# A change to a kernel

A Trainium2 kernel in raw Bass. Each change is traced through the code before it is run; then its result is given, and at the end why.

## The inputs

The reference program's inputs, by name, type and shape:

~~~text
x: float32 [3125, 256]
src: int32 [53125]
dst: int32 [53125]
edge_attr_64: float32 [53125, 64]
edge_type_16: int32 [53125]
edge_weight: float32 [53125]
L0_gnn_W1: float32 [256, 256]
L0_gnn_b1: float32 [256]
L0_gnn_W2: float32 [256, 256]
L0_gnn_b2: float32 [256]
L1_gnn_relvectors: float32 [16, 256]
L1_gnn_w_ih: float32 [768, 256]
L1_gnn_w_hh: float32 [768, 256]
L1_gnn_b_ih: float32 [768]
L1_gnn_b_hh: float32 [768]
L2_gnn_ln_g: float32 [256]
L2_gnn_ln_b: float32 [256]
L2_gnn_Wq: float32 [256, 256]
L2_gnn_bq: float32 [256]
L2_gnn_Wk: float32 [256, 256]
L2_gnn_bk: float32 [256]
L2_gnn_Wv: float32 [256, 256]
L2_gnn_bv: float32 [256]
L2_gnn_Wo: float32 [256, 256]
L2_gnn_bo: float32 [256]
L2_gnn_Wdk: float32 [256, 64]
L2_gnn_bdk: float32 [256]
L2_gnn_Wdv: float32 [256, 64]
L2_gnn_bdv: float32 [256]
L3_gnn_W: float32 [256, 256]
L3_gnn_b: float32 [256]
~~~

## The kernel

This version passes the check below. Parts that the changes do not touch are left out, as marked.

~~~python
from contextlib import ExitStack
import numpy as np
import concourse.bass as bass
import concourse.mybir as mybir
F32 = mybir.dt.float32
F16 = mybir.dt.float16
BF16 = mybir.dt.bfloat16
I32 = mybir.dt.int32
ALU = mybir.AluOpType
ACT = mybir.ActivationFunctionType
AX = mybir.AxisListType
P = 128
NODES = 3125
EDGES = 53125
D = 256
HALF = D // P
ATTR = 64
RELS = 16
NODE_TILES = -(-NODES // P)
NODES_P = NODE_TILES * P
EDGE_TILES = -(-EDGES // P)
EDGES_P = EDGE_TILES * P
NO_NODE = 4095
SEL_J = 4
SEL_P = EDGE_TILES // SEL_J
BUILD_W = 8
# ... lines 27 to 31 left out
BUILD_GROUPS = BUILD_BATCHES * BATCH_GROUPS
BUILD_STEPS = BUILD_GROUPS * BUILD_GROUP
BUILD_COLS = NODE_TILES * BUILD_W
SLOT_COLS = 256
REGION_COLS = (BUILD_GROUP + 2) * SLOT_COLS
ADJ_COLS = NODES_P + BUILD_GROUP * BUILD_W
BASE_BITS = 9
BASE_PACK = 1 << BASE_BITS
HIST_BITS = 5
HIST_PACK = 1 << HIST_BITS
EDGE_STEPS = EDGE_TILES + NODE_TILES - 1
CHUNK = 400
CHUNKS = NODES_P // CHUNK
RESTORED = 2
# ... lines 46 to 53 stand in the diff
class Chain:
    def __init__(self, engine, sem):
        self.engine, self.sem, self.n = engine, sem, 0
    def __call__(self, instruction):
        self.n += 1
        instruction.then_inc(self.sem, 1)
        self.engine.wait_ge(self.sem, self.n)
class Scope:
    def __init__(self, nc, name):
        self.nc, self.name, self.stack, self.semaphores = nc, name, ExitStack(), []
# ... lines 64 to 71 left out
    def sb(self, name, shape, dt=F32):
        return self.stack.enter_context(self.nc.sbuf_tensor(f"{self.name}_{name}", list(shape), dt))
    def ps(self, name, shape, dt=F32):
        return self.stack.enter_context(self.nc.psum_tensor(f"{self.name}_{name}", list(shape), dt))
    def sem(self, name):
        self.semaphores.append(self.nc.alloc_semaphore(name=f"{self.name}_{name}"))
        return self.semaphores[-1]
    def sems(self, name, n):
        return [self.sem(f"{name}{k}") for k in range(n)]
    def block(self):
        return self.stack.enter_context(self.nc.Block())
def prepare(nc, io, keep):
# ... lines 84 to 90 left out
    ROWS = EDGE_STEPS // SEL_J
    with Scope(nc, "prep") as sc:
# ... lines 93 to 96 left out
        wts, held_wts, angle, cut = (sc.sb(n, by_edge) for n in ("wts", "held_wts", "angle", "cut"))
# ... lines 98 to 121 left out
        rows = sc.sb("rows", [ROWS, SEL_J, P], F16)
# ... lines 123 to 135 left out
        counts = sc.sb("counts", [P, NODE_TILES * RELS])
# ... lines 137 to 139 left out
        sums = sc.ps("sums", [P, 8, 512])
        scale = PowerScale(sc, keep["x_scale"][:, :], sums[:, 3, :])
# ... lines 142 to 149 left out
        block = sc.block()
# ... lines 151 to 376 left out
        def _(pe):
# ... lines 378 to 396 left out
            for b in range(SEL_J):
                for j in range(SEL_J):
                    last = nc.tensor.matmul(sums[0:ROWS, 7, b * P:(b + 1) * P], pick_e[:, j, b * ROWS:(b + 1) * ROWS],
# ... lines 400 to 414 left out
            with pe.Fori(0, 5) as i:
                _, at = nc.values_load_multi_w_load_instructions(
# ... lines 417 to 424 left out
                for slot in range(2):
                    pe.wait_ge(hots, i * 4 + slot * 2 + 2)
                    pe.sem_inc(tick, 1)
                    for k in range(HIST_BATCH):
                        if k % HIST_GROUP == 0:
                            place_now = place_of(slot, k // HIST_GROUP)
                        last = nc.tensor.matmul(
# ... lines 432 to 434 left out
                    last.then_inc(used, 1)
            pe.wait_ge(used, 10)
            nc.tensor.matmul(hist_ps, zero[:, 0:P], zero[:, :], start=False, stop=True,
                             skip_group_check=True).then_inc(summed, 1)
            pe.wait_ge(moved_b, 2)
            scale.on_tensor(nc, pe, keep["ident"][:, :])
            pe.wait_ge(turned, 1)
            for g in range(turns):
                if g >= 2:
                    pe.wait_ge(turned_out, g - 1)
                for b in range(min(4, NODE_TILES - 4 * g)):
                    t = 4 * g + b
                    last = nc.tensor.transpose(sums[0:RELS, 1 + g % 2, b * P:(b + 1) * P],
                                               counts[:, t * RELS:(t + 1) * RELS], keep["ident"][:, :])
                last.then_inc(turned, 1)
def change_loops(nc, keep, how, looped):
    flat = keep["adj"][:, :, :].rearrange("p t d -> p (t d)")
    most = (NODE_TILES - 1) * (ADJ_COLS + P)
    blocks = flat[:, 0:most].rearrange("p (t d) -> p t d", d=ADJ_COLS + P)[:, :, 0:P]
    ones = keep["ident"][:, :].unsqueeze(1).broadcast_to([P, NODE_TILES - 1, P])
# ... lines 455 to 468 stand in the diff
                         stop=True).then_inc(self.spread, 1)
    def on_vector(self, nc, dve, own):
        dve.wait_ge(self.spread, 1)
        own(nc.vector.reduce_max(self.top[:, :], self.bank[:, 0:P], axis=AX.X))
        own(nc.vector.tensor_scalar(self.top[:, :], self.top[:, :], 2.0 ** -100, None, ALU.max))
        own(nc.vector.tensor_scalar(self.bits[:, :], self.top[:, :].bitcast(I32), 23, None, ALU.logical_shift_right))
        own(nc.vector.tensor_scalar(self.exponent[:, 0:1], self.bits[:, :], -1.0, 268.0, ALU.mult, ALU.add))
        own(nc.vector.tensor_scalar(self.exponent[:, 1:2], self.bits[:, :], 14.0, None, ALU.subtract))
        own(nc.vector.tensor_scalar(self.scales.bitcast(I32), self.exponent[:, :], 23, None, ALU.logical_shift_left))
def build_matrix(nc, io, keep):
    SLOTS = 2
    BATCHES = BUILD_BATCHES
    BODY = 4
    with Scope(nc, "build") as sc:
# ... lines 483 to 486 left out
        part = sc.ps("part", [P, 2, REGION_COLS])
        zeroed, cleared, rows_hot, cols_hot, summed, added, copied, looped, tick = (
            sc.sem(n) for n in ("zeroed", "cleared", "rows_hot", "cols_hot", "summed", "added", "copied",
                                "looped", "tick"))
        flat = part[:, :, :].rearrange("p r c -> p (r c)")
        adj = keep["adj"]
# ... lines 493 to 501 left out
        block = sc.block()
        @block.gpsimd
        def _(pool):
            nc.gpsimd.memset(zero[:, :], 0.0).then_inc(zeroed, 1)
            nc.gpsimd.memset(adj[:, :, 0:BUILD_W], 0.0).then_inc(cleared, 1)
        @block.vector
        def _(dve):
# ... lines 509 to 518 left out
            def add(n, g, columns):
# ... lines 520 to 525 left out
                at = adj[:, :, bass.ds(columns[g], BUILD_W)]
# ... lines 527 to 603 left out
def aggregate(nc, io, keep, name, source, scaled=False, relations=False, save=False, restore=False, scales=None,
              attr_peak=False, attr_split=None):
    SLOTS = 5
    with Scope(nc, name) as sc:
        grow, shrink = (NORMED_SCALE, 1.0 / NORMED_SCALE) if scales is None else (scales[:, 0:1], scales[:, 1:2])
        parts = sc.sb("parts", [P, NODE_TILES, 2, D], F16)
        raw = sc.sb("raw", [P, SLOTS, D])
        staged = sc.sb("staged", [P, HALF, CHUNK])
        ps = sc.ps("sums", [P, 2, HALF, 512])
        if relations:
            counts = sc.sb("counts", [RELS, CHUNK])
            vectors = sc.sb("vectors", [RELS, D])
# ... lines 616 to 618 left out
            attr_seen, chain_sem = sc.sem("attr_seen"), sc.sem("chain")
            attr_scale = PowerScale(sc, keep["attr_scale"][:, :], sc.ps("peak_ps", [P, 512]))
        if attr_split is not None:
            attr_raw, attr_parts = sc.sb("attr_raw", [P, SPLIT_COLS]), keep["attr_parts"]
# ... lines 623 to 625 left out
        prepared, high_done, low_done, summed, out0, out1, free, tick = (
            sc.sem(n) for n in ("prepared", "high_done", "low_done", "summed", "out0",
                                "out1", "free", "tick"))
        stored = sc.sems("stored", HALF)
        saved, restored = sc.sem("saved"), sc.sem("restored")
        block = sc.block()
        adj = keep["adj"]
        rows = source.rearrange("(t p) f -> t p f", p=P)
# ... lines 634 to 820 left out
                attr_scale.on_tensor(nc, pe, keep["ident"][:, :])
SLOTS = 5
ROUNDS = NODE_TILES // SLOTS
def each(engine, i, waits, emit, done, tick=None):
# ... lines 825 to 832 left out
        for to, source, _, _ in loads:
            sp.dma_start(to(k), source(k)).then_inc(loaded[k], 16)
    with sp.Fori(1, ROUNDS) as i:
        for to, source, free, ahead in loads:
# ... lines 837 to 841 left out
class Norm:
    def __init__(self, sc):
        self.stats = sc.sb("stats", [P, SLOTS, 6])
        self.mean_var = sc.sb("mean_var", [P, SLOTS, 2])
        self.spread = sc.sb("spread", [P, SLOTS])
        self.inverse = sc.sb("inverse", [P, SLOTS])
        self.power = sc.sb("power", [P, SLOTS])
        (self.stat_done, self.mean_done, self.spread_done, self.inverse_done, self.power_set,
         self.tick) = (sc.sem(n) for n in ("stat_done", "mean_done", "spread_done", "inverse_done", "power_set",
                                           "norm_tick"))
    def statistics(self, nc, dve, i, between=None):
        each(dve, i, [self.stat_done], lambda k: nc.vector.bn_aggr(self.mean_var[:, k, :], self.stats[:, k, :]),
             self.mean_done, self.tick)
        dve.wait_ge(self.mean_done, i * SLOTS + SLOTS)
        nc.vector.tensor_scalar(self.spread[:, :], self.mean_var[:, :, 1], LN_EPS, None,
                                ALU.add).then_inc(self.spread_done, 1)
        if between is not None:
            between()
        dve.wait_ge(self.inverse_done, i + 1)
    def on_vector(self, nc, dve, i, y, before, out, done, between=None):
        each(dve, i, [before], lambda k: nc.vector.bn_stats(self.stats[:, k, :], y(k)), self.stat_done)
        self.statistics(nc, dve, i, between)
        for k in range(SLOTS):
            nc.vector.tensor_scalar(out(k), y(k), self.mean_var[:, k, 0:1], self.inverse[:, k:k + 1], ALU.subtract,
                                    ALU.mult).then_inc(done, 1)
    def set_power(self, nc, pool):
        nc.gpsimd.memset(self.power[:, :], -0.5).then_inc(self.power_set, 1)
        pool.wait_ge(self.power_set, 1)
    def on_pool(self, nc, pool, i):
        pool.wait_ge(self.spread_done, i + 1)
        nc.gpsimd.tensor_tensor(self.inverse[:, :], self.spread[:, :], self.power[:, :],
                                ALU.pow).then_inc(self.inverse_done, 1)
def round_rows(a, i):
    return a[bass.ds(i * (SLOTS * P), SLOTS * P), :].rearrange("(k p) f -> p k f", p=P)
def finish_rounds(nc, pool, norm, stores, ready, ahead, stored, tick, norm_ahead=False):
# ... lines 877 to 883 left out
        pool.wait_ge(ready, i * SLOTS + SLOTS + ahead)
        pool.sem_inc(tick, 1)
        for dest, what in stores:
            pool.dma_start(round_rows(dest, i), what(i)).then_inc(stored, 16)
    if norm_ahead:
        pool.wait_ge(ready, ROUNDS * SLOTS + ahead)
# ... lines 890 to 895 stand in the diff
    with Scope(nc, name) as sc:
        w = sc.sb("w", [P, HALF, D])
        b = sc.sb("b", [P, D])
        agg = sc.sb("agg", [P, SLOTS, HALF, P])
        y = sc.sb("y", [P, SLOTS, D])
        result = sc.sb("result", [P, NODE_TILES, D])
        ps = sc.ps("ps", [P, SLOTS, 512])
        norm = Norm(sc) if residual is not None else None
        x = keep.get("rows_of_slots") if norm and relu else (sc.sb("x", [P, SLOTS, D]) if norm else None)
        loaded = sc.sems("loaded", SLOTS)
        consts, multiplied, biased, activated, ready, stored, tick = (
            sc.sem(n) for n in ("consts", "multiplied", "biased", "activated", "ready", "stored", "tick"))
        if scales is not None:
            peak_ps = sc.ps("peak_ps", [P, 512])
            scale = PowerScale(sc, scales, peak_ps)
            peaks = sc.sb("peaks", [P, ROUNDS])
            chain_sem, round_peak = sc.sem("chain"), sc.sem("round_peak")
        block = sc.block()
        dinv = lambda i, k: keep["dinv"][:, bass.ds(i * SLOTS + k, 1)]
# ... lines 915 to 919 left out
        def _(sp):
            sp.dma_start(w[:, :, :], weight.rearrange("(h p) n -> p h n", p=P)).then_inc(consts, 16)
            sp.dma_start(b[:, :], bias).then_inc(consts, 16)
            load_slots(sp, loads, loaded)
        @block.tensor
        def _(pe):
            pe.wait_ge(consts, 32)
            with pe.Fori(0, ROUNDS) as i:
                for k in range(SLOTS):
                    pe.wait_ge(loaded[k], i * (16 * len(loads)) + 16 * len(loads))
                    pe.sem_inc(tick, 1)
                    pe.wait_ge(biased, i * SLOTS + k + 1)
                    pe.sem_inc(tick, 1)
                    for h in range(HALF):
                        last = nc.tensor.matmul(ps[:, k, 0:D], agg[:, k, h, :], w[:, h, :], start=(h == 0),
# ... lines 935 to 937 left out
                scale.on_tensor(nc, pe, keep["ident"][:, :])
# ... lines 939 to 969 left out
        def _(pool):
            finish_rounds(nc, pool, norm, [(dest, lambda i: result[:, bass.ds(i * SLOTS, SLOTS), :])], ready, SLOTS,
                          stored, tick)
def gru_update(nc, io, keep):
    PS = 3
# ... lines 975 to 987 left out
        ps = sc.ps("ps", [P, PS, 2, 512])
        norm = Norm(sc)
        result = sc.sb("result", [P, NODE_TILES, D])
        agg_in, rows_in, x_in = sc.sems("agg_in", SLOTS), sc.sems("rows_in", SLOTS), sc.sems("x_in", SLOTS)
# ... lines 992 to 1000 left out
        bias_peak = sc.sb("bias_peak", [2, 1])
        w_scale = sc.sb("w_scale", [P, 2])
        scale = PowerScale(sc, w_scale[:, :], turned_ps[:, 0, :])
        dkv_in, scaled = sc.sem("dkv_in"), sc.sem("scaled")
        block = sc.block()
# ... lines 1006 to 1037 left out
                sp.dma_start(x_in_rows[:, k, :], tile_rows(io["x1"])(k)).then_inc(rows_in[k], 16)
                sp.dma_start(agg[:, k, :, :], agg_tiles(io)(k)).then_inc(agg_in[k], 16)
            for k in range(SLOTS):
                sp.dma_start(x[:, k, :], tile_rows(io["x1"])(k)).then_inc(x_in[k], 16)
# ... lines 1042 to 1046 left out
                                 tile_rows(io["x1"])(i * SLOTS + k)).then_inc(rows_in[k], 16)
# ... lines 1048 to 1053 left out
                    sp.dma_start(x[:, k, :], tile_rows(io["x1"])(i * SLOTS + k)).then_inc(x_in[k], 16)
        @block.tensor
        def _(pe):
            scale.on_tensor(nc, pe, keep["ident"][:, :])
            pe.wait_ge(scaled, 1)
            pe.wait_ge(consts, 64)
            def turn(i, k):
                pe.wait_ge(rows_in[k], i * 16 + 16)
                pe.sem_inc(tick, 1)
                pe.wait_ge(x_ready, i * SLOTS + k + (2 if k == 0 else 1))
                pe.sem_inc(tick, 1)
                for h in range(HALF):
                    last = nc.tensor.transpose(turned_ps[:, k % 2, h * P:(h + 1) * P], x_in_rows[:, k, h * P:(h + 1) * P],
                                               keep["ident"][:, :])
                last.then_inc(turned, 1)
# ... lines 1069 to 1159 left out
        def _(pool):
            finish_rounds(nc, pool, norm, [(io["x2"], lambda i: result[:, bass.ds(i * SLOTS, SLOTS), :])], ready, SLOTS,
                          stored, tick)
def attention_inputs(nc, io, keep):
    with Scope(nc, "qkv") as sc:
# ... lines 1165 to 1174 left out
        scale = PowerScale(sc, keep["q_scale"][:, :], turned_ps[:, 0, :])
        peaks = sc.sb("peaks", [P, ROUNDS])
        chain_sem, round_peak = sc.sem("chain"), sc.sem("round_peak")
        ps = sc.ps("ps", [P, 3, 2, 512])
        norm = Norm(sc)
        loaded, stored = sc.sems("loaded", SLOTS), sc.sem("stored")
        consts, normed, gained, shifted, turned, x_ready, multiplied, ready, tick, cleared = (
            sc.sem(n) for n in ("consts", "normed", "gained", "shifted", "turned", "x_ready", "multiplied", "ready",
                                "tick", "cleared"))
        block = sc.block()
        PS = 3
        @block.sync
        def _(sp):
            sp.dma_start(w[:, :, :], io["w_qkv"].rearrange("(h p) n -> p h n", p=P)).then_inc(consts, 16)
            sp.dma_start(b[:, :], io["b_qkv"]).then_inc(consts, 16)
            sp.dma_start(gain[:, :], io["ln_g"]).then_inc(consts, 16)
            sp.dma_start(shift[:, :], io["ln_b"]).then_inc(consts, 16)
            load_slots(sp, [(lambda k: x[:, k, :], tile_rows(io["x2"]), normed, 0)], loaded)
# ... lines 1193 to 1239 left out
            def turn(i, k):
                pe.wait_ge(shifted, i * SLOTS + k + 1)
                pe.sem_inc(tick, 1)
                pe.wait_ge(x_ready, i * SLOTS + k + (2 if k == 0 else 1))
                pe.sem_inc(tick, 1)
                for h in range(HALF):
                    last = nc.tensor.transpose(turned_ps[:, k % 2, h * P:(h + 1) * P], y[:, k, h * P:(h + 1) * P],
                                               keep["ident"][:, :])
                last.then_inc(turned, 1)
# ... lines 1249 to 1265 left out
            scale.on_tensor(nc, pe, keep["ident"][:, :])
# ... lines 1267 to 1278 left out
        def _(pool):
            nc.gpsimd.memset(keep["total"][:, :, :], 0.0).then_inc(cleared, 1)
            finish_rounds(nc, pool, norm, [(io["kv"], lambda i: result[:, bass.ds(i * SLOTS, SLOTS), :])],
                          ready, SLOTS, stored, tick, norm_ahead=True)
def attention_edges(nc, io, keep):
    G = 4
    U = 2 * G
    BODY = 50
    GROUPS = EDGE_STEPS // G
    LOOPS = -(-GROUPS // BODY)
    RING = 5
    LAST = (LOOPS - 1) * BODY
    TAIL = GROUPS - LAST
    ROUND = 2 * RING
    with Scope(nc, "edges") as outer:
        place = outer.sb("place", [P, EDGE_STEPS], F16)
        cut = outer.sb("cut", [P, EDGE_STEPS])
# ... lines 1296 to 1304 left out
            high_done, low_done, loaded = (sc.sem(n) for n in ("high_done", "low_done", "loaded"))
# ... lines 1306 to 1308 left out
            def _(sp):
                sp.dma_start(src_row[:, :], io["src_row"]).then_inc(loaded, 16)
                sp.dma_start(column[:, :], io["edge_columns"].rearrange("(o s) -> o s", o=1)).then_inc(loaded, 16)
                sp.dma_start(packed[:, :], io["edge_groups"].rearrange("(o s) -> o s", o=1)).then_inc(loaded, 16)
                sp.dma_start(place[:, :], io["edge_places"]).then_inc(loaded, 16)
                sp.dma_start(cut[:, :], io["edge_cuts"]).then_inc(loaded, 16)
                sp.dma_start(same[:, :], io["edge_same"]).then_inc(loaded, 16)
                sp.wait_ge(loaded, 96)
            @block.scalar
            def _(act):
                for at in tiles:
                    nc.scalar.activation(q_parts[:, at, 0, :], keep["q"][:, at, :], ACT.Identity,
                                         scale=keep["q_scale"][:, 0:1]).then_inc(high_done, 1)
            @block.vector
            def _(dve):
                def low(n):
                    at = tiles[n]
                    dve.wait_ge(high_done, n + 1)
                    nc.vector.scalar_tensor_tensor(q_parts[:, at, 1, :], keep["q"][:, at, :], keep["q_scale"][:, 0:1],
                                                   q_parts[:, at, 0, :], ALU.mult, ALU.subtract).then_inc(low_done, 1)
                for n in range(len(tiles)):
                    low(n)
# ... lines 1331 to 1374 left out
                def columns(first, count):
                    return nc.values_load_multi_w_load_instructions(
                        column[0:1, bass.ds(first * G, count * G)], engines=[mybir.EngineType.SP], min_val=0,
                        max_val=EDGES_P - P,
                        skip_runtime_bounds_check_because="the chip counted these tiles itself")[1]
# ... lines 1380 to 1527 left out
                def turn(g, m, value, more=True):
                    gate(g, m)
                    copy_later(g, m - 1, value)
                    mark(g, m)
                    if more:
                        activate(g, m + 1, range(G))
# ... lines 1534 to 1623 left out
def attention_update(nc, io, keep):
    with Scope(nc, "attn") as sc:
# ... lines 1626 to 1632 left out
        ps = sc.ps("ps", [P, SLOTS, 512])
        norm = Norm(sc)
        result = sc.sb("result", [P, NODE_TILES, D])
        s_in, x_in = sc.sems("s_in", SLOTS), sc.sems("x_in", SLOTS)
        stored, restored = sc.sem("stored"), sc.sem("restored")
        consts, turned, s_ready, multiplied, biased, added, ready, tick = (
            sc.sem(n) for n in ("consts", "turned", "s_ready", "multiplied", "biased", "added", "ready", "tick"))
        block = sc.block()
# ... lines 1641 to 1644 left out
                sp.dma_start(keep["adj"][:, tiles, columns], io["adj_copy"][:, tiles, columns]).then_inc(restored, 16)
# ... lines 1646 to 1648 left out
                sp.dma_start(s[:, k, :], tile_rows(io["edge_sum"])(k)).then_inc(s_in[k], 16)
                sp.dma_start(x[:, k, :], tile_rows(io["x2"])(k)).then_inc(x_in[k], 16)
# ... lines 1651 to 1654 left out
                    sp.dma_start(s[:, k, :], tile_rows(io["edge_sum"])(i * SLOTS + k)).then_inc(s_in[k], 16)
# ... lines 1656 to 1658 left out
                    sp.dma_start(x[:, k, :], tile_rows(io["x2"])(i * SLOTS + k)).then_inc(x_in[k], 16)
            sp.wait_ge(restored, 16 * (1 + NODE_TILES - SLOTS))
        @block.tensor
        def _(pe):
# ... lines 1663 to 1672 left out
            with pe.Fori(0, ROUNDS) as i:
                turn(i, 0)
                for k in range(SLOTS):
# ... lines 1676 to 1681 left out
                    for h in range(HALF):
                        last = nc.tensor.matmul(ps[:, k, 0:D], s_t[:, k, h, :], w[:, h, :], start=(h == 0), stop=(h == 1))
                    last.then_inc(multiplied, 1)
        @block.scalar
        def _(act):
            act.sem_inc(s_ready, 2)
            with act.Fori(0, ROUNDS) as i:
                for k in range(SLOTS):
                    act.wait_ge(biased, i * SLOTS + k + 1)
                    act.sem_inc(tick, 1)
                    act.wait_ge(turned, i * SLOTS + k + 1)
                    nc.scalar.activation(s_t[:, k, :, :].rearrange("p h n -> p (h n)"), turned_ps[:, k % 2, 0:D],
                                         ACT.Copy).then_inc(s_ready, 1)
        @block.vector
        def _(dve):
            dve.sem_inc(ready, SLOTS)
            dve.sem_inc(biased, SLOTS)
            dve.wait_ge(consts, 32)
            with dve.Fori(0, ROUNDS) as i:
                each(dve, i, [multiplied, ready], lambda k: nc.vector.tensor_tensor(
                    y[:, k, :], ps[:, k, 0:D], b[:, :], ALU.add), biased)
                for k in range(SLOTS):
                    dve.wait_ge(x_in[k], i * 16 + 16)
                    dve.wait_ge(biased, i * SLOTS + k + 1 + SLOTS)
# ... lines 1706 to 1710 left out
        def _(pool):
            finish_rounds(nc, pool, norm, [(io["x3"], lambda i: result[:, bass.ds(i * SLOTS, SLOTS), :])], ready, SLOTS,
                          stored, tick)
def program(nc, io):
    with Scope(nc, "all") as sc:
        keep = {
            "dinv": sc.sb("dinv", [P, NODE_TILES]),
            "ident": sc.sb("ident", [P, P]),
            "x_scale": sc.sb("x_scale", [P, 2]),
            "z_scale": sc.sb("z_scale", [P, 2]),
            "q_scale": sc.sb("q_scale", [P, 2]),
            "attr_scale": sc.sb("attr_scale", [P, 2]),
# ... lines 1723 to 1725 left out
        with Scope(nc, "first") as held:
            tables = held.sb("tables", [P, 2 * BUILD_STEPS + BUILD_COLS + BUILD_GROUPS])
            halves = tables[:, 0:BUILD_STEPS + BUILD_COLS].bitcast(F16)
            keep["rows"], keep["keys"] = halves[:, 0:BUILD_STEPS], halves[:, BUILD_STEPS:2 * BUILD_STEPS]
            keep["key_of"] = halves[:, 2 * BUILD_STEPS:]
            keep["tables"] = tables
            places = tables[0:1, BUILD_STEPS + BUILD_COLS:].bitcast(I32)
            keep["offset"] = places[:, 0:BUILD_STEPS]
# ... lines 1734 to 1750 stand in the diff
            keep["w_high"], keep["w_low"], keep["bias_parts"] = (
                held.sb(n, [P, 2 * D], F16) for n in ("w_high", "w_low", "bias_parts"))
            keep["bias_row"] = held.sb("bias_row", [P, P], F16)
            keep["d_scale"] = held.sb("d_scale", [P, 1])
            gru_update(nc, io, keep)
            attention_inputs(nc, io, keep)
# ... lines 1757 to 1762 left out
def kernel(**inputs):
# ... lines 1764 to 1785 left out
    def rows(v):
# ... lines 1787 to 1811 left out
    scratch("dst_place", [EDGE_STEPS, P], F16)
    scratch("edge_places", [P, EDGE_STEPS], F16)
    scratch("edge_cuts", [P, EDGE_STEPS])
    scratch("src_row", [P, EDGE_STEPS], I32)
    scratch("edge_columns", [EDGE_STEPS], I32)
    scratch("edge_groups", [EDGE_STEPS // 8], I32)
    scratch("edge_same", [P, EDGE_STEPS // 4])
# ... lines 1819 to 1825 stand in the diff
    program(nc, io)
    r = run_bass_kernel_spmd(nc, [arrays], core_ids=[0])
    return r.results[0]["out"][0:NODES]
~~~

## The check

Each version is built for the chip and then run in the instruction-level simulator with its race detector on. The run must end, and the outputs must be finite and agree with the reference within bounds. A version can fail by a data race, a semaphore race, a deadlock, NaN or inf, wrong values, a read of memory that it has not written, or a refusal by the build. The simulator fills memory that was never written with NaN and refuses most reads of bytes that still belong to an earlier tile. The race detector takes semaphore waits and drains, with what follows from them, as order. Queue order serves between TensorE's matmuls and transposes, except in the row-tile case below; on another engine it does not order a compute instruction's write after an earlier compute instruction's read, whatever the distance. It also counts as data races, when nothing orders them, two engines on one PSUM bank and 32-partition quadrant, reads included; two matmuls from different row tiles of one tiling mode into one bank and quadrant; and two Pool instructions in which different Q7 cores both read or both write the same 16 partitions, the cores being counted from each operand's start partition. A wait on an engine's compute instruction covers its earlier compute instructions. Most reads of SBUF or PSUM bytes last written under another tensor's name are refused, padding included.

## Change 1, to the kernel above

~~~diff
--- before.py
+++ after.py
@@ -46,8 +46,8 @@
 LN_EPS = 1e-5
 PEAK_COLS = 832
 PEAK_PIECES = EDGES_P // 2 // PEAK_COLS
-SPLIT_COLS = 832
-SPLIT_PIECES = 16
+SPLIT_COLS = 416
+SPLIT_PIECES = EDGES_P // 2 // SPLIT_COLS
 GROUP_PACK = 1 << 11
 BIAS_ROW = 32768.0
 NORMED_SCALE = 1024.0
@@ -455,14 +455,14 @@
     nc.vector.tensor_tensor(blocks, blocks, ones, how).then_inc(looped, 1)
     nc.vector.tensor_tensor(flat[:, most:most + P], flat[:, most:most + P], keep["ident"][:, :], how).then_inc(looped, 1)
 class PowerScale:
-    def __init__(self, sc, scales, bank):
+    def __init__(self, sc, scales, bank, tag=""):
         self.scales = scales
         self.bank = bank
-        self.peak = sc.sb("peak", [P, 1])
-        self.top = sc.sb("top", [P, 1])
-        self.bits = sc.sb("bits", [P, 1], I32)
-        self.exponent = sc.sb("exponent", [P, 2], I32)
-        self.peaked, self.spread = sc.sem("peaked"), sc.sem("peak_spread")
+        self.peak = sc.sb(tag + "peak", [P, 1])
+        self.top = sc.sb(tag + "top", [P, 1])
+        self.bits = sc.sb(tag + "bits", [P, 1], I32)
+        self.exponent = sc.sb(tag + "exponent", [P, 2], I32)
+        self.peaked, self.spread = sc.sem(tag + "peaked"), sc.sem(tag + "peak_spread")
     def on_tensor(self, nc, pe, ident):
         pe.wait_ge(self.peaked, 1)
         nc.tensor.matmul(self.bank[:, 0:P], self.peak[:, :].broadcast_to([P, P]), ident, start=True,
@@ -890,6 +890,385 @@
         for dest, what in stores:
             pool.dma_start(round_rows(dest, ROUNDS - 1), what(ROUNDS - 1)).then_inc(stored, 16)
     pool.wait_ge(stored, 16 * len(stores) * ROUNDS)
+CHAIN_TILES = (4, 4, 4, 4, 4, 3, 2)
+CHAIN_FIRST = tuple(sum(CHAIN_TILES[:c]) for c in range(len(CHAIN_TILES)))
+CHAIN_ORDERS = ((0, 1, 2, 3, 4, 5, 6), (1, 0, 2, 3, 4, 5, 6), (0, 2, 1, 3, 4, 5, 6))
+CHAIN_WIDTH = 4 * P
+PEAKS_AT = (6, 6, 6, 6, 4, 4, 0)
+SPLITS_AT = (5, 5, 5, 5, 5, 4, 3)
+def layers(nc, io, keep):
+    CHUNKS_IN = len(CHAIN_TILES)
+    PASSES = len(CHAIN_ORDERS)
+    STEPS = [(p, c) for p in range(PASSES) for c in CHAIN_ORDERS[p]]
+    TURN = 4
+    with Scope(nc, "layers") as sc:
+        held = sc.sb("held", [P, NODE_TILES, D])
+        staged = sc.sb("staged", [P, HALF, CHAIN_WIDTH])
+        y = sc.sb("y", [P, 4, D])
+        w = [sc.sb(f"w{p}", [P, HALF, D]) for p in range(2)]
+        b = [sc.sb(f"b{p}", [P, D]) for p in range(2)]
+        dz = sc.sb("dz", [P, NODE_TILES])
+        stats = sc.sb("stats", [P, 4, 6])
+        mean_var = sc.sb("mean_var", [P, 4, 2])
+        spread = sc.sb("spread", [P, 4])
+        inverse = sc.sb("inverse", [P, 4])
+        power = sc.sb("power", [P, 4])
+        bias_peak = sc.sb("bias_peak", [P, 1])
+        sums = sc.ps("sums", [P, 2, HALF, CHAIN_WIDTH])
+        turned = sc.ps("turned", [P, 4, 512])
+        attr_scale = PowerScale(sc, keep["attr_scale"][:, :], turned[:, 3, :])
+        with_bound = PowerScale(sc, keep["z_scale"][:, :], turned[:, 3, :], "bound_")
+        attr_raw, attr_parts = keep["attr_raw"], keep["attr_parts"]
+        adj = keep["adj"]
+        spare = held[:, :, :].bitcast(F16)
+        counts = w[0][0:RELS, :, :].rearrange("p h f -> p (h f)")
+        vectors = b[0][0:RELS, :]
+        x_in, x_stored, saved, back0, back1, consts = (sc.sem(n) for n in (
+            "x_in", "x_stored", "saved", "back0", "back1", "consts"))
+        x_rows = sc.sems("x_rows", ROUNDS)
+        (prepared, high_done, low_done, summed, out0, out1, biased, activated, multiplied, stat_done, mean_done,
+         spread_done, inverse_done, power_set, normed, looped, chain_sem, tick) = (sc.sem(n) for n in (
+             "prepared", "high_done", "low_done", "summed", "out0", "out1", "biased", "activated", "multiplied",
+             "stat_done", "mean_done", "spread_done", "inverse_done", "power_set", "normed", "looped", "chain", "tick"))
+        peak_in, split_in, split_stored = sc.sems("peak_in", 2), sc.sems("split_in", 2), sc.sems("split_stored", 2)
+        attr_seen, attr_scaled, rounded, rest = (sc.sem(n) for n in ("attr_seen", "attr_scaled", "rounded", "rest"))
+        rel_in, vec_in, scaled_vec = (sc.sem(n) for n in ("rel_in", "vec_in", "scaled_vec"))
+        sum_stored = sc.sems("sum_stored", HALF)
+        block = sc.block()
+        def tiles_of(c):
+            return range(CHAIN_FIRST[c], CHAIN_FIRST[c] + CHAIN_TILES[c])
+        def width(c):
+            return CHAIN_TILES[c] * P
+        def columns(c):
+            return slice(CHAIN_FIRST[c] * P, CHAIN_FIRST[c] * P + width(c))
+        def made(g):
+            return sum(CHAIN_TILES[c] for _, c in STEPS[:g])
+        def made_at(p, t):
+            order = [s for c in CHAIN_ORDERS[p] for s in tiles_of(c)]
+            return NODE_TILES * (p + 1) + order.index(t) + 1
+        def matrix(p, c, s):
+            if p > 0 and c == 0:
+                return spare[:, s, 0:width(c)]
+            if p == 2 and c == 1:
+                return adj[:, s, 0:width(c)]
+            return adj[:, s, columns(c)]
+        def parts(p, s):
+            return spare[:, s, :] if p == 0 else adj[:, s, (p - 1) * CHAIN_WIDTH:p * CHAIN_WIDTH]
+        def loops_done(c):
+            order = [d for d in CHAIN_ORDERS[1] if d != 1] + [1]
+            return sum(CHAIN_TILES[d] for d in order[:order.index(c) + 1])
+        def shrink(p):
+            return (keep["x_scale"][:, 1:2], keep["z_scale"][:, 1:2], 1.0 / NORMED_SCALE)[p]
+        def split_before(p, j):
+            return (p - 1) * sum(SPLITS_AT) + sum(SPLITS_AT[:j])
+        @block.sync
+        def _(sp):
+            def load_piece(n):
+                sp.dma_start(attr_raw[:, n % 2, :], io["attr_t"][:, n * SPLIT_COLS:(n + 1) * SPLIT_COLS]).then_inc(
+                    split_in[n % 2], 16)
+            def split_pieces(p, j):
+                for n in range(split_before(p, j), split_before(p, j) + SPLITS_AT[j]):
+                    sp.wait_ge(rest, n + 1)
+                    sp.sem_inc(tick, 1)
+                    if n + 2 < SPLIT_PIECES:
+                        load_piece(n + 2)
+                    for half in range(2):
+                        at = half * (EDGES_P // 2) + n * SPLIT_COLS
+                        sp.dma_start(
+                            io["attr_parts"].rearrange("(a f) e -> f a e", a=2)[:, :, at:at + SPLIT_COLS],
+                            attr_parts[half * ATTR:(half + 1) * ATTR, n % 2, :, :]).then_inc(split_stored[n % 2], 16)
+            def save(c):
+                sp.dma_start(io["adj_copy"][:, :, columns(c)], adj[:, :, columns(c)]).then_inc(saved, 16)
+            for n in range(ROUNDS):
+                rows = slice(n * SLOTS * P, (n + 1) * SLOTS * P)
+                sp.dma_start(held[:, n * SLOTS:(n + 1) * SLOTS, :],
+                             io["x"][rows, :].rearrange("(t p) f -> p t f", p=P)).then_inc(x_rows[n], 16)
+            for p in range(2):
+                sp.dma_start(w[p][:, :, :], io[f"w{p + 1}"].rearrange("(h p) n -> p h n", p=P)).then_inc(consts, 16)
+                sp.dma_start(b[p][:, :], io[f"b{p + 1}"]).then_inc(consts, 16)
+            save(0)
+            for c in range(1, CHUNKS_IN):
+                sp.wait_ge(saved, 16 * c)
+                sp.sem_inc(tick, 1)
+                save(c)
+            sp.wait_ge(saved, 16 * CHUNKS_IN)
+            sp.sem_inc(tick, 1)
+            sp.wait_ge(summed, CHUNKS_IN)
+            sp.sem_inc(tick, 1)
+            sp.dma_start(spare[:, :, :], io["adj_copy"][:, :, columns(0)]).then_inc(back0, 16)
+            sp.wait_ge(attr_scaled, 1)
+            sp.sem_inc(tick, 1)
+            load_piece(0)
+            load_piece(1)
+            for j in range(CHUNKS_IN):
+                split_pieces(1, j)
+            sp.wait_ge(multiplied, NODE_TILES)
+            sp.sem_inc(tick, 1)
+            sp.dma_start(vectors, io["relvectors"]).then_inc(vec_in, 16)
+            for j, c in enumerate(CHAIN_ORDERS[2]):
+                g = 2 * CHUNKS_IN + j
+                sp.wait_ge(summed, g)
+                sp.sem_inc(tick, 1)
+                if j == 0:
+                    sp.dma_start(adj[:, :, 0:CHAIN_WIDTH], io["adj_copy"][:, :, columns(1)]).then_inc(back1, 16)
+                sp.dma_start(counts[:, 0:width(c)], io["rel_counts"][:, columns(c)]).then_inc(rel_in, 16)
+                for h, out in enumerate((out0, out1)):
+                    sp.wait_ge(out, g + 1)
+                    sp.sem_inc(tick, 1)
+                    sp.dma_start(io["agg_t"][h, :, columns(c)], staged[:, h, 0:width(c)]).then_inc(sum_stored[h], 16)
+                split_pieces(2, j)
+            for h in range(HALF):
+                sp.wait_ge(sum_stored[h], 16 * CHUNKS_IN)
+                sp.sem_inc(tick, 1)
+            for r in range(2):
+                sp.wait_ge(split_stored[r], 16 * SPLIT_PIECES)
+                sp.sem_inc(tick, 1)
+        @block.gpsimd
+        def _(pool):
+            nc.gpsimd.memset(power[:, :], -0.5).then_inc(power_set, 1)
+            for piece in range(PEAK_PIECES):
+                if piece >= 2:
+                    pool.wait_ge(attr_seen, piece - 1)
+                    pool.sem_inc(tick, 1)
+                pool.dma_start(keep["attr_slots"][:, piece % 2, :],
+                               io["attr_t"][:, piece * PEAK_COLS:(piece + 1) * PEAK_COLS]).then_inc(
+                                   peak_in[piece % 2], 16)
+            pool.wait_ge(power_set, 1)
+            pool.sem_inc(tick, 1)
+            for j, c in enumerate(CHAIN_ORDERS[1]):
+                rows = columns(c)
+                n = CHAIN_TILES[c]
+                g = CHUNKS_IN + j
+                pool.wait_ge(low_done, NODE_TILES + made(g))
+                pool.sem_inc(tick, 1)
+                if j:
+                    pool.wait_ge(x_stored, 16 * j)
+                    pool.sem_inc(tick, 1)
+                pool.dma_start(y[:, 0:n, :], io["x"][rows, :].rearrange("(t p) f -> p t f", p=P)).then_inc(x_in, 16)
+                pool.wait_ge(spread_done, j + 1)
+                nc.gpsimd.tensor_tensor(inverse[:, 0:n], spread[:, 0:n], power[:, 0:n], ALU.pow).then_inc(inverse_done, 1)
+                pool.wait_ge(normed, made(g + 1) - NODE_TILES)
+                pool.sem_inc(tick, 1)
+                pool.dma_start(io["x1"][rows, :].rearrange("(t p) f -> p t f", p=P), y[:, 0:n, :]).then_inc(x_stored, 16)
+            pool.wait_ge(x_stored, 16 * CHUNKS_IN)
+        @block.tensor
+        def _(pe):
+            def turn(g):
+                p, c = STEPS[g]
+                pe.wait_ge(out0, g + 1)
+                pe.sem_inc(tick, 1)
+                pe.wait_ge(out1, g + 1)
+                pe.sem_inc(tick, 1)
+                if made(g):
+                    pe.wait_ge(activated, made(g))
+                    pe.sem_inc(tick, 1)
+                for k in range(CHAIN_TILES[c]):
+                    for h in range(HALF):
+                        last = nc.tensor.matmul(turned[:, k, 0:D], staged[:, h, k * P:(k + 1) * P], w[p][:, h, :],
+                                                start=(h == 0), stop=(h == HALF - 1))
+                    last.then_inc(multiplied, 1)
+            pe.wait_ge(consts, 64)
+            pe.sem_inc(tick, 1)
+            for g, (p, c) in enumerate(STEPS):
+                j = g % CHUNKS_IN
+                if g >= 2:
+                    pe.wait_ge(out0, g - 1)
+                    pe.sem_inc(tick, 1)
+                    pe.wait_ge(out1, g - 1)
+                    pe.sem_inc(tick, 1)
+                if p > 0 and c == 0:
+                    pe.wait_ge(back0, 16)
+                    pe.sem_inc(tick, 1)
+                if p == 2:
+                    pe.wait_ge(looped, loops_done(c))
+                    pe.sem_inc(tick, 1)
+                for s in range(NODE_TILES):
+                    if j == 0:
+                        pe.wait_ge(low_done, s + 1 if p == 0 else made_at(p - 1, s))
+                        pe.sem_inc(tick, 1)
+                    for h in range(HALF):
+                        for part in range(2):
+                            last = nc.tensor.matmul(
+                                sums[:, g % 2, h, 0:width(c)],
+                                parts(p, s)[:, part * D + h * P:part * D + (h + 1) * P], matrix(p, c, s),
+                                start=(s == 0 and part == 0),
+                                stop=(s == NODE_TILES - 1 and part == 1 and p < 2))
+                    if s == TURN and 0 < g <= 2 * CHUNKS_IN:
+                        turn(g - 1)
+                    if s == 3 * TURN and g == 0:
+                        with_bound.on_tensor(nc, pe, keep["ident"][:, :])
+                    if s == 3 * TURN and g == CHUNKS_IN:
+                        attr_scale.on_tensor(nc, pe, keep["ident"][:, :])
+                if p == 2:
+                    pe.wait_ge(scaled_vec, 1)
+                    pe.sem_inc(tick, 1)
+                    pe.wait_ge(rel_in, 16 * j + 16)
+                    pe.sem_inc(tick, 1)
+                    for h in range(HALF):
+                        last = nc.tensor.matmul(sums[:, g % 2, h, 0:width(c)], vectors[:, h * P:(h + 1) * P],
+                                                counts[:, 0:width(c)], start=False, stop=True)
+                last.then_inc(summed, 1)
+        @block.scalar
+        def _(act):
+            def round_tile(p, t, temp):
+                nc.scalar.activation(parts(p, t)[:, 0:D], temp, ACT.Identity,
+                                     scale=NORMED_SCALE if p == 2 else 1.0).then_inc(high_done, 1)
+            for t in range(NODE_TILES):
+                act.wait_ge(prepared, t + 1)
+                act.sem_inc(tick, 1)
+                round_tile(0, t, y[:, t % 4, :])
+            for g, (p, c) in enumerate(STEPS):
+                j = g % CHUNKS_IN
+                if p < 2 or j == 0:
+                    if g:
+                        act.wait_ge(multiplied, made(g))
+                        act.sem_inc(tick, 1)
+                else:
+                    act.wait_ge(sum_stored[0], 16 * j)
+                    act.sem_inc(tick, 1)
+                act.wait_ge(summed, g + 1)
+                nc.scalar.activation(staged[:, 0, 0:width(c)], sums[:, g % 2, 0, 0:width(c)], ACT.Identity,
+                                     scale=shrink(p)).then_inc(out0, 1)
+                if p < 2:
+                    if j == 0:
+                        act.wait_ge(saved, 16 * CHUNKS_IN if p else 16)
+                        act.sem_inc(tick, 1)
+                    for k, t in enumerate(tiles_of(c)):
+                        act.wait_ge((activated, normed)[p], made(g) - p * NODE_TILES + k + 1)
+                        act.sem_inc(tick, 1)
+                        round_tile(p + 1, t, y[:, k, :])
+                if p:
+                    for n in range(split_before(p, j), split_before(p, j) + SPLITS_AT[j]):
+                        if n >= 2:
+                            act.wait_ge(split_stored[n % 2], 32 * (n // 2))
+                            act.sem_inc(tick, 1)
+                        act.wait_ge(split_in[n % 2], 16 * (n // 2) + 16)
+                        act.sem_inc(tick, 1)
+                        nc.scalar.activation(attr_parts[:, n % 2, 0, :], attr_raw[:, n % 2, :], ACT.Identity,
+                                             scale=keep["attr_scale"][:, 0:1]).then_inc(rounded, 1)
+        @block.vector
+        def _(dve):
+            own = Chain(dve, chain_sem)
+            def rest_of_tile(p, t, temp, scale):
+                if scale is None:
+                    nc.vector.tensor_tensor(parts(p, t)[:, D:2 * D], temp, parts(p, t)[:, 0:D],
+                                            ALU.subtract).then_inc(low_done, 1)
+                else:
+                    nc.vector.scalar_tensor_tensor(parts(p, t)[:, D:2 * D], temp, scale, parts(p, t)[:, 0:D], ALU.mult,
+                                                   ALU.subtract).then_inc(low_done, 1)
+            def first_parts(tiles):
+                for t in tiles:
+                    dve.wait_ge(x_rows[t // SLOTS], 16)
+                    if t >= 4:
+                        dve.wait_ge(low_done, t - 3)
+                    nc.vector.tensor_scalar(y[:, t % 4, :], held[:, t, :], keep["dinv"][:, t:t + 1],
+                                            keep["x_scale"][:, 0:1], ALU.mult, ALU.mult).then_inc(prepared, 1)
+                for t in tiles:
+                    dve.wait_ge(high_done, t + 1)
+                    rest_of_tile(0, t, y[:, t % 4, :], None)
+            def bound():
+                dve.wait_ge(consts, 64)
+                own(nc.vector.tensor_reduce(with_bound.peak[:, :], w[0][:, :, :], AX.XY, ALU.max,
+                                            apply_absolute_value=True))
+                own(nc.vector.tensor_reduce(bias_peak[:, :], b[0][:, :], AX.X, ALU.max, apply_absolute_value=True))
+                own(nc.vector.tensor_scalar(with_bound.peak[:, :], with_bound.peak[:, :], keep["x_scale"][:, 1:2],
+                                            D * 32768.0, ALU.mult, ALU.mult))
+                own(nc.vector.tensor_tensor(with_bound.peak[:, :], with_bound.peak[:, :], bias_peak[:, :], ALU.add))
+                nc.vector.nop().then_inc(with_bound.peaked, 1)
+                with_bound.on_vector(nc, dve, own)
+                own(nc.vector.tensor_scalar(dz[:, :], keep["dinv"][:, :], keep["z_scale"][:, 0:1], None, ALU.mult))
+            def peaks(j):
+                first = sum(PEAKS_AT[:j])
+                for piece in range(first, first + PEAKS_AT[j]):
+                    dve.wait_ge(peak_in[piece % 2], 16 * (piece // 2) + 16)
+                    nc.vector.tensor_reduce(keep["attr_peaks"][:, piece:piece + 1],
+                                            keep["attr_slots"][:, piece % 2, :], AX.X, ALU.max,
+                                            apply_absolute_value=True).then_inc(attr_seen, 1)
+                if first + PEAKS_AT[j] == PEAK_PIECES and PEAKS_AT[j]:
+                    dve.wait_ge(attr_seen, PEAK_PIECES)
+                    own(nc.vector.reduce_max(attr_scale.peak[:, :], keep["attr_peaks"], axis=AX.X))
+                    nc.vector.nop().then_inc(attr_scale.peaked, 1)
+            def without_loops(p, c):
+                for t in tiles_of(c):
+                    at = (t - CHAIN_FIRST[c]) * P
+                    ones = matrix(p, c, t)[:, at:at + P]
+                    nc.vector.tensor_tensor(ones, ones, keep["ident"][:, :], ALU.subtract).then_inc(looped, 1)
+            def finish(g):
+                p, c = STEPS[g]
+                n = made(g)
+                for k, t in enumerate(tiles_of(c)):
+                    dve.wait_ge(multiplied, n + k + 1)
+                    if p == 0:
+                        if n + k >= 4:
+                            dve.wait_ge(low_done, NODE_TILES + n)
+                        else:
+                            dve.wait_ge(low_done, NODE_TILES)
+                    to = y[:, k, :] if p == 0 else turned[:, k, 0:D]
+                    nc.vector.scalar_tensor_tensor(to, turned[:, k, 0:D], keep["dinv"][:, t:t + 1], b[p][:, :], ALU.mult,
+                                                   ALU.add).then_inc(biased, 1)
+                if p:
+                    dve.wait_ge(x_in, 16 * (g - CHUNKS_IN) + 16)
+                for k, t in enumerate(tiles_of(c)):
+                    dve.wait_ge(biased, n + k + 1)
+                    if p == 0:
+                        nc.vector.tensor_scalar(y[:, k, :], y[:, k, :], 0.0, dz[:, t:t + 1], ALU.max,
+                                                ALU.mult).then_inc(activated, 1)
+                    else:
+                        nc.vector.scalar_tensor_tensor(y[:, k, :], turned[:, k, 0:D], 0.0, y[:, k, :], ALU.max,
+                                                       ALU.add).then_inc(activated, 1)
+                if p:
+                    n = made(g) - NODE_TILES
+                    tiles = CHAIN_TILES[c]
+                    for k in range(tiles):
+                        dve.wait_ge(activated, NODE_TILES + n + k + 1)
+                        nc.vector.bn_stats(stats[:, k, :], y[:, k, :]).then_inc(stat_done, 1)
+                    for k in range(tiles):
+                        dve.wait_ge(stat_done, n + k + 1)
+                        nc.vector.bn_aggr(mean_var[:, k, :], stats[:, k, :]).then_inc(mean_done, 1)
+                    dve.wait_ge(mean_done, n + tiles)
+                    nc.vector.tensor_scalar(spread[:, 0:tiles], mean_var[:, 0:tiles, 1], LN_EPS, None,
+                                            ALU.add).then_inc(spread_done, 1)
+                    dve.wait_ge(inverse_done, g - CHUNKS_IN + 1)
+                    for k in range(tiles):
+                        nc.vector.tensor_scalar(y[:, k, :], y[:, k, :], mean_var[:, k, 0:1], inverse[:, k:k + 1],
+                                                ALU.subtract, ALU.mult).then_inc(normed, 1)
+                for k, t in enumerate(tiles_of(c)):
+                    dve.wait_ge(high_done, NODE_TILES + made(g) + k + 1)
+                    rest_of_tile(p + 1, t, y[:, k, :], NORMED_SCALE if p else None)
+            for first in range(0, NODE_TILES, 4):
+                first_parts(range(first, min(first + 4, NODE_TILES)))
+            bound()
+            for g, (p, c) in enumerate(STEPS):
+                j = g % CHUNKS_IN
+                if p < 2 or j == 0:
+                    if g:
+                        dve.wait_ge(multiplied, made(g))
+                else:
+                    dve.wait_ge(sum_stored[1], 16 * j)
+                dve.wait_ge(summed, g + 1)
+                nc.vector.tensor_scalar(staged[:, 1, 0:width(c)], sums[:, g % 2, 1, 0:width(c)], shrink(p), None,
+                                        ALU.mult).then_inc(out1, 1)
+                if p == 1 and c != 1:
+                    without_loops(1, c)
+                if p < 2:
+                    finish(g)
+                if p == 0:
+                    peaks(j)
+                    if j == CHUNKS_IN - 1:
+                        attr_scale.on_vector(nc, dve, own)
+                        nc.vector.nop().then_inc(attr_scaled, 1)
+                else:
+                    for n in range(split_before(p, j), split_before(p, j) + SPLITS_AT[j]):
+                        dve.wait_ge(rounded, n + 1)
+                        nc.vector.scalar_tensor_tensor(
+                            attr_parts[:, n % 2, 1, :], attr_raw[:, n % 2, :], keep["attr_scale"][:, 0:1],
+                            attr_parts[:, n % 2, 0, :], ALU.mult, ALU.subtract).then_inc(rest, 1)
+                if p == 1 and j == CHUNKS_IN - 1:
+                    dve.wait_ge(vec_in, 16)
+                    nc.vector.tensor_scalar(vectors, vectors, NORMED_SCALE, None, ALU.mult).then_inc(scaled_vec, 1)
+                if p == 2 and j == 0:
+                    dve.wait_ge(back1, 16)
+                    without_loops(2, 1)
 def agg_tiles(io):
     return lambda t: io["agg_t"][:, :, bass.ds(t * P, P)].rearrange("h p n -> p h n")
 def gcn_update(nc, io, keep, name, weight, bias, dest, residual=None, relu=True, scales=None):
@@ -1734,17 +2113,12 @@
             keep["base"] = places[:, BUILD_STEPS:BUILD_STEPS + BUILD_GROUPS // 2]
             keep["attr_slots"] = tables[:, 0:2 * PEAK_COLS].rearrange("p (s e) -> p s e", s=2)
             keep["attr_parts"] = tables[:, 0:2 * SPLIT_COLS].bitcast(F16).rearrange("p (s a e) -> p s a e", a=2, s=2)
+            keep["attr_raw"] = tables[:, 2 * SPLIT_COLS:4 * SPLIT_COLS].rearrange("p (s e) -> p s e", s=2)
             keep["attr_peaks"] = tables[:, 2 * PEAK_COLS:2 * PEAK_COLS + PEAK_PIECES]
-            keep["rows_of_slots"] = tables[:, 0:SLOTS * D].rearrange("p (k f) -> p k f", f=D)
             prepare(nc, io, keep)
             keep["adj"] = held.sb("adj", [P, NODE_TILES, ADJ_COLS], F16)
             build_matrix(nc, io, keep)
-            aggregate(nc, io, keep, "agg0", io["x"], scaled=True, save=True, scales=keep["x_scale"],
-                      attr_peak=True)
-            gcn_update(nc, io, keep, "gcn0", io["w1"], io["b1"], io["z1"], scales=keep["z_scale"][:, :])
-            aggregate(nc, io, keep, "agg1", io["z1"], scales=keep["z_scale"], attr_split=0)
-            gcn_update(nc, io, keep, "gcn1", io["w2"], io["b2"], io["x1"], residual=io["x"])
-            aggregate(nc, io, keep, "agg2", io["x1"], relations=True, attr_split=1)
+            layers(nc, io, keep)
         with Scope(nc, "third") as held:
             keep["q"] = held.sb("q", [P, NODE_TILES, D])
             keep["total"] = held.sb("total", [P, NODE_TILES + 3, D])
@@ -1819,7 +2193,7 @@
     scratch("attr_parts", [2 * ATTR, EDGES_P], F16)
     scratch("adj_copy", [P, NODE_TILES, NODES_P], F16)
     scratch("agg_t", [HALF, P, NODES_P])
-    for name in ("z1", "x1", "x2", "x3", "edge_sum"):
+    for name in ("x1", "x2", "x3", "edge_sum"):
         scratch(name, [NODES_P, D])
     scratch("kv", [NODES_P, 2 * D])
     scratch("out", [NODES_P, D], kind="ExternalOutput")
~~~

### Trace

1. The hunks, in order.
   - Constants: `SPLIT_COLS` 832→416, `SPLIT_PIECES` 16→26624/416 = 64.
   - `PowerScale` gains `tag`, prefixing its tensor and semaphore names.
   - New `layers`: tensors `held`, `staged`, `y`, `w`, `b` and small ones; PSUM `sums` [P,2,2,512] and `turned` [P,4,512]; about 48 semaphores; 21 steps in three passes.
   - `program`: `attr_raw` becomes a view of `tables`, `rows_of_slots` goes, and five calls become `layers`.
   - The scratch tensor `z1` goes.

2. Constants and views. NODE_TILES = 25, EDGES_P = 53248, PEAK_PIECES = 32. `PEAKS_AT` sums to 32; `SPLITS_AT` sums to 32, twice 64. `CHAIN_TILES` sums to 25. In `tables`, `attr_parts` covers words 0:832, `attr_raw` 832:1664, `attr_slots` 0:1664, `attr_peaks` 1664:1696. The old views already reached word 1696. All lie under one tensor name.

3. Space. PSUM: 4+4 banks, exactly eight. SBUF: `held` 25600, `staged` 4096, `y` 4096, `w` 4096, `b` 2048, small ones about 320 to 640, so about 40.3 to 40.6 KB. The old agg2 held at least 25600+5120+3200+1600+1024+3328 = 39872. Growth is under 1 KB; the widths of `adj` and `tables` depend on omitted lines, so no total can be formed. Some risk remains.

4. First parts. Does ACT overwrite x in `held` before it is read? `parts(0,t)` is `spare[:, t, :]`, the same bytes as `held[:, t, :]`. DVE reads the tile and increments `prepared`; ACT waits `prepared, t + 1`. DVE's low half waits `high_done, t + 1`. `y` slot reuse at t=4 waits `low_done` ≥ 1, at t=24 ≥ 21, and each low follows ACT's read. Closed.

5. The bound. Each in-place `peak` write is waited through `own`, then the nop raises `peaked`. The Trainium skill's PSUM page warns that a nop increment is no completion signal, but here the semaphore wait stands before it. PE meets this at g=0, s=12, while DVE finishes all 25 first parts without PE, so there is no cycle. Numerically, z·dinv is bounded by D·max|w|·32768·x_scale[1] plus the bias: the degree cancels against the squared dinv. A loose bound costs a few powers of two; high plus low halves retain enough bits.

6. PSUM bank `turned[:,3]`. Bound matmul at g=0; `turn(0)` at g=1, s=4 waits `out1` ≥ 1, which DVE issues after the waited bound reads. The attribute matmul at g=7, s=12 follows `turn(6)`, which uses banks 0 and 1; the last bank-3 reader, finish(4), precedes `peaked`, raised after finish(5). `turn(7)` waits `out1` ≥ 8, after DVE's `on_vector`. Other turns wait `activated` ≥ made(g), after every reader. For `sums`, step g waits both outs ≥ g−1, and ACT and DVE take separate h banks. No collision.

7. `adj` reuse. At g=0, ACT writes `adj[:, t, 0:256]` after `summed` ≥ 1 and `saved` ≥ 16; later steps read columns from 512. At g=7 (p=1, c=1) PE reads 512:1024; ACT then writes `parts(2)` there after `summed` ≥ 8 and `saved` ≥ 112. DVE's low halves follow `high_done`. The back0 DMA into `spare` waits `saved` 112 and `summed` 7, when pass 0's parts are dead. The back1 DMA into `adj` 0:512 waits `summed` ≥ 14, when pass 1's parts are dead. All ordered.

8. Self loops. DVE edits chunk c after `summed` ≥ g+1. `loops_done`: c=0→4, 2→8, 3→12, 4→16, 5→19, 6→21, 1→25. DVE increments in order 0,2,3,4,5,6, then chunk 1 after back1. PE waits 4 at g=14, 8 at g=15 and 25 at g=16; the last also orders the back1 bytes. The saved copy precedes all edits.

9. Could the pass boundary deadlock? At g=7, s=0..4 needs `low_done` up to 30, while tiles 23 and 24 come from finish(6), which needs `turn(6)` at s=4. PE gets there first. At g=14, `made_at(1,s)` for s=0..4 is 55,56,57,58,51; finish(13) is needed only for tiles 23 and 24. Closed.

10. `y` and norm in pass 1. Pool loads x after `low_done` ≥ 25+made(g): 50 at j=0, all earlier uses finished; later loads also wait `x_stored`. DVE waits `x_in` 16j+16. Before new `bn_stats`, the earlier `mean_done` wait covers stats readers; `mean_var` readers are covered because `high_done` follows ACT's `normed` wait; `spread` reuse follows `inverse_done`; Pool's next `inverse` follows its `normed` wait. Closed.

11. `staged`. Step g waits `multiplied` ≥ made(g); at g=14 that is 50, supplied by `turn(13)`. In later pass-2 steps, ACT and DVE wait their own half's `sum_stored` ≥ 16j. SP reads after the matching out. Closed.

12. Attributes. Pool's piece n reuses a slot after `attr_seen` ≥ n−1; its last waits are satisfied by DVE at g=5 without pass 1. `attr_scaled` follows all peaks, then SP loads `attr_raw` over `attr_slots`. Piece n on ACT waits `split_stored` ≥ 32·(n//2), two stores per earlier piece of that slot; its load waits `rest` ≥ n−1. The final value per slot is 32·32 = 1024 = 16·64. No two piece counts can satisfy one wait early.

13. Reused `w[0]` and `b[0]`. Is `multiplied` ≥ 25 enough while DVE still reads the bias? Alone, no. But SP has already waited `rest` ≥ 32, issued by DVE after finish(13), so the bias reads are finished. DVE waits `vec_in` only after its piece 31, so SP is not blocked. `counts` reloads wait `summed` ≥ g; PE waits `rel_in` and `scaled_vec`.

14. SP in pass 2: at j it waits both outs, stores, then serves five or fewer pieces. ACT and DVE reach those pieces after their outs and before the next step. Pieces 32 and 33 are already loaded at n=30 and 31. PE may wait for the next counts, but no piece needs that next step. No cycle.

15. Legality. Every vector operation has at most one PSUM tensor input; Pool touches only SBUF. Matmuls fill at most 512 fp32 columns. Each sums group opens with s=0, part=0 and closes at its last matmul, pass 2 at the relation term. Tagged names are distinct. `keep.get("rows_of_slots")` now gives None; whether a later gcn call needs it lies in omitted lines, yet that memory belongs to the scope that ends here.

16. No fault follows from the printed lines. The riskiest new access is the vectors load over `b[0]`, closed by `sp.wait_ge(rest, n + 1)` in pass 1's pieces. Residual doubt is SBUF space and an ordering missed among the many reuses. The forecast is a pass.

Verdict before the run: it passes the check (chance of passing: 77 in 100).

### Result

The version passed the check. It also gave the right result on a Trainium2 chip.

## Why change 1 passed

A near version deadlocked:

~~~text
DeadlockException: Deadlock detected!
simulate(): machine quiescent with 17 timeline(s) still parked — deadlock:
  core 0 I-2547: parked on SemWait { wait: SyncWait { sync_type: semaphore, id: 119, ant_name: Some("layers_out0"), wait_mode: sem_ge_imm, wait_value: Some(15), wait_reg: None }, receive_overhead_ns: 0 }
  core 0 I-4837: parked on SemWait { wait: SyncWait { sync_type: semaphore, id: 145, ant_name: Some("layers_scaled_vec"), wait_mode: sem_ge_imm, wait_value: Some(1), wait_reg: None }, receive_overhead_ns: 12 }
[cut]
~~~

From that version to this one:

~~~diff
--- before.py
+++ after.py
@@ -1264,9 +1264,10 @@
                             attr_parts[:, n % 2, 1, :], attr_raw[:, n % 2, :], keep["attr_scale"][:, 0:1],
                             attr_parts[:, n % 2, 0, :], ALU.mult, ALU.subtract).then_inc(rest, 1)
+                if p == 1 and j == CHUNKS_IN - 1:
+                    dve.wait_ge(vec_in, 16)
+                    nc.vector.tensor_scalar(vectors, vectors, NORMED_SCALE, None, ALU.mult).then_inc(scaled_vec, 1)
                 if p == 2 and j == 0:
                     dve.wait_ge(back1, 16)
                     without_loops(2, 1)
-                    dve.wait_ge(vec_in, 16)
-                    nc.vector.tensor_scalar(vectors, vectors, NORMED_SCALE, None, ALU.mult).then_inc(scaled_vec, 1)
 def agg_tiles(io):
     return lambda t: io["agg_t"][:, :, bass.ds(t * P, P)].rearrange("h p n -> p h n")
~~~

The order most easily broken is the one around `scaled_vec` at the start of pass 2. At g=14, PE waits `scaled_vec` ≥ 1 before the relation matmul, and only after that does `last.then_inc(summed, 1)` bring `summed` to 15. At g=14 DVE waits for `multiplied` ≥ 50 and then at `dve.wait_ge(summed, g + 1)`, that is 15, so the scaling must be issued before that wait. Here it is: `if p == 1 and j == CHUNKS_IN - 1:` places it at the end of g=13. Its own wait, `vec_in` ≥ 16, can be met. SP needs `rest` ≥ 32 and `multiplied` ≥ 25 before loading `vectors`, and DVE has issued pieces 29 to 31 by then.

The near version scaled under `p == 2 and j == 0`, behind the `summed` wait. PE then waits for DVE and DVE for PE. Its message shows I-4837 parked on `layers_scaled_vec` ≥ 1, a semaphore on which only PE waits, first at g=14, and I-2547 on `layers_out0` ≥ 15, which is SP's wait, since PE's own wait for 15 comes only at g=16; ACT, which raises `out0`, also lacks `summed` 15. DVE's own parked line is cut, so its place is read from the code.

The deciding rule comes from the code: an increment must not stand behind a wait that needs it. The chip run of this version also gave the right result.

The trace in hindsight. The forecast was right. Step 13 came nearest: "DVE waits vec_in only after its piece 31, so SP is not blocked" holds, since DVE issues pieces 29 to 31 first. It lists PE's `scaled_vec` wait but does not set it against DVE's `summed` ≥ 15 wait. Steps 9 and 14 test other cycles, so the main risk was only half closed.



Step 3 (widths of `adj` and `tables`), the degree argument in step 5 and the `rows_of_slots` doubt in step 15 rested on left-out lines or a guess. The pass settles space and, for this input, the bound's precision.

To carry over. When a unit of preparation such as scaling a matmul operand is placed in an unrolled multi-engine loop, check that its increment is issued before any wait on that engine which needs the matmul's own completion.
